# A change to a kernel

A Trainium2 kernel in raw Bass. Each change is traced through the code before it is run; then its result is given, and at the end why.

## The inputs

From the reference program:

~~~python
kernel_name = 'mk_sandwich_d1_jaxref_r8_e04fa8'
_drawn_inputs = setup_inputs
def setup_inputs(seed: int=0):
    np.random.seed(seed)
    _w = jnp.asarray
    def _L0_attn_setup():
        import jax, jax.numpy as jnp
        import numpy as np
        DIM = 256
        HIDDEN = 256
        HEADS = 4
        HD = HIDDEN // HEADS
        EPS = 1e-06
        BATCH = 4
        SEQ = 256
        key = jax.random.key(seed)
        k0, k1, k2, k3 = jax.random.split(key, 4)
        s = 0.02
        x = jax.random.normal(k0, (BATCH, SEQ, DIM), dtype=jnp.float32)
        W_in = jax.random.normal(k1, (HIDDEN, DIM), dtype=jnp.float32) * s
        W_gate = jax.random.normal(k2, (4 * HIDDEN, HIDDEN), dtype=jnp.float32) * s
        b_gate = jnp.zeros((4 * HIDDEN,), dtype=jnp.float32)
        rms_w = jnp.ones((HD,), dtype=jnp.float32)
        W_out = jax.random.normal(k3, (DIM, HIDDEN), dtype=jnp.float32) * s
        return {'x': x, 'W_in': W_in, 'W_gate': W_gate, 'b_gate': b_gate, 'rms_w': rms_w, 'W_out': W_out}
    _L0_attn_in = _L0_attn_setup()
    def _L0_ffn_setup():
        import jax, jax.numpy as jnp
        import numpy as np
        ALPHA = 1.702
        LIMIT = 7.0
        TOP_K = 4
        B, S, H = (1, 128, 256)
        E, D = (16, 256)
        key = jax.random.key(seed)
        ks = jax.random.split(key, 7)
        s = 0.02
        return {'hidden_states': jax.random.normal(ks[0], (B, S, H), dtype=jnp.float32), 'router_weight': jax.random.normal(ks[1], (E, H), dtype=jnp.float32) * s, 'router_bias': jax.random.normal(ks[2], (E,), dtype=jnp.float32) * s, 'gate_up_proj': jax.random.normal(ks[3], (E, H, 2 * D), dtype=jnp.float32) * s, 'gate_up_proj_bias': jax.random.normal(ks[4], (E, 2 * D), dtype=jnp.float32) * s, 'down_proj': jax.random.normal(ks[5], (E, D, H), dtype=jnp.float32) * s, 'down_proj_bias': jax.random.normal(ks[6], (E, H), dtype=jnp.float32) * s}
    _L0_ffn_in = _L0_ffn_setup()
    _d = {'L0_attn_x': _L0_attn_in['x'], 'L0_attn_W_in': _L0_attn_in['W_in'], 'L0_attn_W_gate': _L0_attn_in['W_gate'], 'L0_attn_b_gate': _L0_attn_in['b_gate'], 'L0_attn_rms_w': _L0_attn_in['rms_w'], 'L0_attn_W_out': _L0_attn_in['W_out'], 'L0_ffn_router_weight': _L0_ffn_in['router_weight'], 'L0_ffn_router_bias': _L0_ffn_in['router_bias'], 'L0_ffn_gate_up_proj': _L0_ffn_in['gate_up_proj'], 'L0_ffn_gate_up_proj_bias': _L0_ffn_in['gate_up_proj_bias'], 'L0_ffn_down_proj': _L0_ffn_in['down_proj'], 'L0_ffn_down_proj_bias': _L0_ffn_in['down_proj_bias']}
    _x0 = _d['L0_attn_x']
    _d['L0_attn_x'] = jax.random.normal(jax.random.fold_in(jax.random.key(seed), 1), (16, 256, 256), dtype=_x0.dtype)
    del _x0
    return _d
def setup_inputs(seed=0):
    import zlib
    import numpy as np
    out = dict(_drawn_inputs(seed))
    spreads = {'L0_attn_b_gate': (0.0, 0.1), 'L0_attn_rms_w': (1.0, 0.2)}
    factors = {}
    for name, (base, spread) in spreads.items():
        noise = np.random.default_rng([zlib.crc32(name.encode()), seed]).standard_normal(out[name].shape)
        drawn = base * np.exp(spread * noise) if base else spread * noise
        out[name] = jnp.asarray(drawn.astype(out[name].dtype))
    for name, factor in factors.items():
        out[name] = (out[name] * factor).astype(out[name].dtype)
    return out
~~~

## The kernel

This version passes the check below. Parts that the changes do not touch are left out, as marked.

~~~python
import concourse.bass as bass
from concourse import mybir
from contextlib import ExitStack
import math
import numpy as np
P = 128
BATCH, SEQ, DIM = 16, 256, 256
TOKENS = BATCH * SEQ
HEADS, HD = 4, 64
PAIRS = 2
KT = DIM // P
BLK = 512
BT = BLK // P
NBLK = TOKENS // BLK
NTILE = TOKENS // P
GATES = 4 * DIM
CHUNKS = GATES // P
E, TOPK, FF = 16, 4, 256
# ... lines 19 to 21 left out
ZROWS = TOKENS * TOPK
TILES = -(-(ZROWS + E * (P - 1)) // P)
UN = 8
# ... lines 25 to 28 left out
TURNS = -(-TILES // UN)
TILES = TURNS * UN
HELD = 12
SPARE = TILES - ZROWS // P
# ... lines 33 to 35 left out
LN_EPS, RMS_EPS = 1e-5, 1e-6
MAGIC = float(0x5F3759DF)
SUMS = 2
PART = 1024
PARTS_GU, PARTS_DN = E * KT * 2 * FF // PART, E * KT * DIM // PART
PARTS = PARTS_GU + PARTS_DN
LATE = 6
AHEAD = 3
# ... lines 44 to 46 left out
C_IDENT, C_HALF, C_IOTA, C_BASE, C_DEST, C_SEL = 0, 128, 130, 146, 162, 178
# ... lines 48 to 80 left out
        self.eng, self.sem, self.n, self.turn = eng, sem, 0, 0
# ... lines 82 to 98 left out
def build(nc, x, w_in, w_gate, b_gate, rms_w, w_out, w_router, b_router, w_gu, b_gu, w_dn, b_dn,
# ... lines 100 to 105 left out
    ds = bass.ds
    ctx = ExitStack()
    with ctx:
        def sb(name, shape, dt=f32):
            return ctx.enter_context(nc.sbuf_tensor(name, shape, dt))
        def sem(name):
            return ctx.enter_context(nc.semaphore(name))
        routed = nc.dram_tensor("routed", [PAD0 + SPARE * P, ROW], f32, kind="Internal").ap()
        neg_mem = nc.dram_tensor("neg_mem", [E, 2 * FF], f32, kind="Internal").ap()
        bias_mem = nc.dram_tensor("bias_mem", [E, 2 * FF], f32, kind="Internal").ap()
        routed16 = routed.bitcast(f16)
        pairs = routed.rearrange("r (c two) -> (r c) two", two=2)
        sums = [nc.dram_tensor(f"sums{a}", [TOKENS + (E + SPARE) * P, DIM], f32, kind="Internal").ap() for a in range(SUMS)]
        X = sb("X", [P, NTILE, DIM])
        W = sb("W", [P, (PARTS + AHEAD) * PART])
# ... lines 121 to 126 stand in the diff
        tab_m = sb("tab_m", [1, TILES], i32)
        tab_pad = sb("tab_pad", [1, E], i32)
        small = sb("small", [P, 1024])
        arena = sb("arena", [P, 11552])
        PS = ctx.enter_context(nc.psum_tensor("PS", [P, 8, 512], f32))
        W16 = W[:, :].bitcast(f16)
        KBf = W[:, 0:B_LEN]
        last_rows = w_gu[P - 1:P, :].rearrange("o (e k x) -> o e k x", e=E, k=KT)[:, :, KT - 1, :]
        ident = K[:, C_IDENT:C_IDENT + P]
        triB, oneB = KB[:, B_TRI:B_TRI + P], KB[:, B_ONE:B_ONE + P]
        at = [0]
        def cut(n, parts=P):
            lo = at[0]
            at[0] += n
            assert at[0] <= 11552
            return arena[0:parts, lo:lo + n]
        WcT = cut(KT * GATES).rearrange("p (k g) -> p k g", k=KT)
        WoT = cut(PAIRS * DIM).rearrange("p (k g) -> p k g", k=PAIRS)
        WrT = cut(KT * E).rearrange("p (k g) -> p k g", k=KT)
        xn = cut(BT * DIM).rearrange("p (j d) -> p j d", j=BT)
        xT = cut(KT * BLK).rearrange("p (k t) -> p k t", k=KT)
        stage = at[0]
        g_o = [cut(PAIRS * BLK).rearrange("p (k t) -> p k t", k=PAIRS) for _ in range(2)]
        cell = [cut(PAIRS * BLK).rearrange("p (k t) -> p k t", k=PAIRS) for _ in range(2)]
        WgT = arena[:, stage:stage + KT * GATES].rearrange("p (k g) -> p k g", k=KT)
        WiT = arena[:, stage + KT * GATES:stage + KT * GATES + KT * DIM].rearrange("p (k g) -> p k g", k=KT)
        g_i, g_c, csq, g_f, cn, hT, yn, x2T = [
            W[:, n * PART:(n + 1) * PART].rearrange("p (k t) -> p k t", k=k)
# ... lines 155 to 164 stand in the diff
        at[0] = 0
        xrow = [cut(DIM).bitcast(f16) for _ in range(UN)]
        xq = [cut(DIM).bitcast(f16).rearrange("p (k t) -> p k t", k=2 * KT) for _ in range(NX)]
        meta = [cut(2) for _ in range(MU)]
        identY = cut(P)
        xT16 = PS[:, 3, 0:DIM].bitcast(f16)
        ah, al = [[cut(DIM // 2).bitcast(f16).rearrange("p (k t) -> p k t", k=KT) for _ in range(2)]
                  for _ in range(2)]
        up, glu = [[cut(FF) for _ in range(2)] for _ in range(2)]
        sg, act_ = [[cut(FF) for _ in range(NB)] for _ in range(2)]
# ... lines 175 to 185 stand in the diff
            sat[0] += n
            assert sat[0] <= 1024
            v = small[0:parts, lo:lo + n]
            return v if dt == f32 else v.bitcast(dt)
        bG = tiny(CHUNKS)
        rmsw = tiny(1)
        r_sub = tiny(E)
        mv1 = tiny(NTILE * 2).rearrange("p (j s) -> p j s", s=2)
        r1 = tiny(NTILE)
        nv, na, nb_, ny = tiny(NTILE), tiny(NTILE), tiny(NTILE), tiny(NTILE)
        st2 = tiny(BT * 6).rearrange("p (j s) -> p j s", s=6)
        mv2 = tiny(BT * 2).rearrange("p (j s) -> p j s", s=2)
        mv3 = tiny(BT * 2).rearrange("p (j s) -> p j s", s=2)
        mr1 = tiny(NTILE)
        rs = tiny(BT + BT * HEADS)
        r2, mr2, mr3 = tiny(BT), tiny(BT), tiny(BT)
        rT = tiny(P, parts=BT * HEADS)
        top = tiny(BT * 8).rearrange("p (j s) -> p j s", s=8)
        topi = tiny(BT * 8, u32).rearrange("p (j s) -> p j s", s=8)
        logit = tiny(BT * E).rearrange("p (j s) -> p j s", s=E)
        topf = tiny(BT * TOPK).rearrange("p (j s) -> p j s", s=TOPK)
# ... lines 207 to 212 stand in the diff
        cnt_i = tiny(1, i32, parts=E)
        ssq = tiny(PARTS)
        peak, peak_all, expo = tiny(1), tiny(1), tiny(1, i32)
        w_scale = [tiny(1), tiny(1)]
        gu_one, gu_inv, act_scale, y_inv = tiny(1), tiny(1), tiny(1), tiny(1)
        gu_hi, gu_lo, glu_hi, tanh_scale = tiny(1), tiny(1), tiny(1), tiny(1)
        oh = sb("oh", [P, BT, TOPK, E])
        prod = sb("prod", [P, BT, TOPK, E])
        ident16 = sb("ident16", [P, P], f16)
        slot_e = sb("slot_e", [P, BT, E])
        chosen = sb("chosen", [P, BT, E], bf16)
        before = sb("before", [P, E], bf16)
        mstep = sb("mstep", [P, E])
        ended = xT[0:E, 0, 0:TILES]
        rowf = xT[0:1, 1, 0:TILES]
        erow = xT[0:1, 1, 256:256 + TILES]
        s_const, s_w, s_moe, s_gate = sem("s_const"), sem("s_w"), sem("s_moe"), sem("s_gate")
        s_last = sem("s_last")
        s_late, squared, peak_ready, peak_mm = sem("s_late"), sem("squared"), sem("peak_ready"), sem("peak_mm")
        scale_ready, high_done, low_done = sem("scale_ready"), sem("high_done"), sem("low_done")
        s_x = [sem(f"s_x{b}") for b in range(2)]
# ... lines 234 to 240 stand in the diff
        u_ready = sem("u_ready")
        cell_ready, csq_ready, ms_mm = sem("cell_ready"), sem("csq_ready"), sem("ms_mm")
        rms_ready, rT_mm, rT_ready, rb_mm = sem("rms_ready"), sem("rT_mm"), sem("rT_ready"), sem("rb_mm")
        cn_ready, tanh_ready, h_ready = sem("cn_ready"), sem("tanh_ready"), sem("h_ready")
        y_mm, r2_ready, yn_ready = sem("y_mm"), sem("r2_ready"), sem("yn_ready")
        r1_ready, r3_ready = sem("r1_ready"), sem("r3_ready")
# ... lines 247 to 255 left out
        x_in = [sem(f"x_in{u}") for u in range(UN)]
        x_mm, xq_ready, ident16_ready = sem("x_mm"), sem("xq_ready"), sem("ident16_ready")
        meta_in = [sem(f"meta_in{u}") for u in range(MU)]
        identY_ready = sem("identY_ready")
        gu_mm = sem("gu_mm")
        sg_ready, act_ready = sem("sg_ready"), sem("act_ready")
# ... lines 262 to 273 stand in the diff
        def steps(eng, step, link=None, per=0):
            for s in range(3):
                step(s, s)
# ... lines 277 to 286 left out
        def held(table, top, eng, first, n):
            _, values = nc.values_load_multi_w_load_instructions(
# ... lines 289 to 308 left out
        def _(sp):
# ... lines 310 to 312 left out
            sp.sem_inc(y2_ready, 2)
            def load_x(b):
                sp.dma_start(X[:, BT * b:BT * (b + 1), :], x_v[:, BT * b:BT * (b + 1), :]).then_inc(s_x[b % 2], 16)
# ... lines 316 to 327 left out
            sp.dma_start(brow, b_gu).then_inc(s_w, 16)
            sp.dma_start(nrow, last_rows.rearrange("o e x -> (o e) x")).then_inc(nrow_in, 16)
            sp.dma_start(r_sub, w_router[P - 1:P, KT - 1, :].to_broadcast([P, E])).then_inc(s_w, 16)
# ... lines 331 to 340 stand in the diff
            sp.dma_start(bias_mem, brow).then_inc(bias_out, 16)
            sp.wait_ge(nrow_ready, 1)
            sp.dma_start(neg_mem, nrow).then_inc(nrow_out, 16)
            def load_weights(lo, hi, done):
                w, first = (w_gu, 0) if lo < PARTS_GU else (w_dn, PARTS_GU)
                sp.dma_start(W[:, (lo + AHEAD) * PART:(hi + AHEAD) * PART],
                             w[:, (lo - first) * PART:(hi - first) * PART]).then_inc(done, 16)
# ... lines 348 to 351 left out
            sp.wait_ge(minus_done, 16 * E)
            sp.wait_ge(bias_out, 16)
# ... lines 354 to 365 stand in the diff
            sp.wait_ge(tab_ready, 1)
            pad = K[:, C_PAD - DIM:C_SPARE]
            for e in range(E):
                first = sp.value_load(tab_pad[0:1, e:e + 1], min_val=e * REGION, max_val=e * REGION + TOKENS)
                sp.dma_start(routed[ds(first, P), :], pad).then_inc(pad_sent, 16)
# ... lines 371 to 374 left out
            for j in range(TILES):
                if len(rows_at) == j:
                    rows_at += held(tab_row, PAD0 + (SPARE - 1) * P, mybir.EngineType.SP, j, min(HELD, TILES - j))
                    pairs_at += held(tab_m, (PAD0 + (SPARE - 1) * P) * (ROW // 2) + DIM // 2 + E - 1,
                                     mybir.EngineType.SP, j, min(HELD, TILES - j))
                u = j % UN
                if j >= UN:
                    sp.wait_ge(x_mm, j + 1 - UN)
                sp.dma_start(xrow[u], routed16[ds(rows_at[j], P), 0:2 * DIM]).then_inc(x_in[u], 16)
                if j >= MU:
                    sp.wait_ge(y_sent[u], 16 * (j // UN - 1))
                sp.dma_start(meta[j % MU], pairs[ds(pairs_at[j], P, ROW // 2), :]).then_inc(meta_in[j % MU], 16)
# ... lines 387 to 394 stand in the diff
            mm = nc.tensor.matmul
            pe.wait_ge(s_gate, 16 * 2)
            for n in range(2):
                for m in range(KT):
                    for k in range(KT):
                        last = mm(PS[:, 2 * n + m, :], WiT[:, k, m * P:(m + 1) * P],
                                  WgT[:, k, n * 512:(n + 1) * 512], start=(k == 0), stop=(k == KT - 1))
                    last.then_inc(wc_mm, 1)
            def transposes_x(t):
                pe.wait_ge(xn_ready, t + 1)
                for k in range(KT):
                    for j in range(BT):
                        last = nc.tensor.transpose(PS[:, k, j * P:(j + 1) * P], xn[:, j, k * P:(k + 1) * P], ident)
# ... lines 408 to 424 left out
            def rms_transpose(t):
                pe.wait_ge(rms_ready, t + 1)
                nc.tensor.transpose(PS[0:BT * HEADS, 6, P:2 * P], rs[:, BT:BT + BT * HEADS], ident).then_inc(rT_mm, 1)
# ... lines 428 to 472 left out
            def peaks(which):
                pe.wait_ge(peak_ready, which + 1)
                nc.tensor.transpose(PS[:, 2, which * P:(which + 1) * P], spread[which], ident).then_inc(peak_mm, 1)
            def step(s, s0, i=None):
                new, mid, old = on(s0, 0), on(s0, 1), on(s0, 2)
# ... lines 478 to 507 left out
            mm(PS[0:E, 1, 0:1], before[:, :], KB[:, B_ONE:B_ONE + 1], start=True, stop=True).then_inc(cnt_mm, 1)
            pe.wait_ge(nt_ready, 1)
            mm(PS[0:E, 2, 0:1], K[0:E, C_TRI16:C_TRI16 + E], nt_col, start=True, stop=True).then_inc(end_mm, 1)
            pe.wait_ge(cmp_ready, 1)
            mm(PS[0:1, 3, 0:TILES], K[0:E, C_TRI16 + E - 1:C_TRI16 + E], ended, start=True, stop=True)
            mm(PS[0:1, 4, 0:TILES], dl_col, ended, start=True, stop=True).then_inc(tab_mm, 1)
# ... lines 514 to 516 left out
            def row_transposes(j):
                pe.wait_ge(x_in[j % UN], 16 * (j // UN + 1))
# ... lines 519 to 539 left out
            def down(j, e):
                pe.wait_ge(y2_ready, j + 1)
# ... lines 542 to 545 left out
                for k in range(KT):
                    hi, lo = [w[:, h * PART // 2 + k * DIM:h * PART // 2 + (k + 1) * DIM] for h in range(2)]
                    mm(acc, ah[j % 2][:, k, :], hi, start=(k == 0), stop=False)
                    mm(acc, ah[j % 2][:, k, :], lo, start=False, stop=False)
                    last = mm(acc, al[j % 2][:, k, :], hi, start=False, stop=(k == KT - 1))
                last.then_inc(y2_mm, 1)
            def tile_step(j, new, old):
                if j + 1 < TILES:
                    row_transposes(j + 1)
                if 0 <= j - A_LAG < TILES:
                    act_transposes(j - A_LAG)
                if j >= D_LAG:
                    down(j - D_LAG, old)
                if j < TILES:
                    gate_up(j, new)
            pe.wait_ge(ident16_ready, 1)
# ... lines 562 to 597 stand in the diff
                return nc.scalar.activation(o, i, ACT.Copy, **kw)
            for n in range(2):
                for m in range(KT):
                    act.wait_ge(wc_mm, 2 * n + m + 1)
                    copy(WcT[:, m, n * 512:(n + 1) * 512], PS[:, 2 * n + m, :]).then_inc(wc_copy, 1)
            def evac_x(t):
                for k in range(KT):
                    act.wait_ge(xT_mm, 2 * t + (k + 1))
                    copy(xT[:, k, :], PS[:, k, :]).then_inc(xT_ready, 1)
            def gate_chunk(t, c, s0):
# ... lines 608 to 615 left out
                nc.scalar.activation((g_c, g_i, g_f, g_o[s0 % 2])[kind][:, q, :], PS[:, 2 + c % 2, :],
                                     ACT.Exp if kind == 1 else ACT.Tanh, bias=bG[:, c:c + 1],
                                     scale=1.0 if kind < 2 else 0.5).then_inc(gate_act, 1)
                if c == 5:
                    act.wait_ge(gate_act, 8 * t + 6)
                    copy(g_f, g_f, bias=0.5, scale=0.5).then_inc(f_ready, 1)
            def norm_x(t):
                for j in range(BT):
                    n = ds(BT * t + j, 1)
# ... lines 625 to 632 stand in the diff
                                                ACT.Identity, bias=mr3[:, j:j + 1], scale=rs[:, j:j + 1])
                last.then_inc(x2_ready, 1)
            def row_high(t, par):
                act.wait_ge(x2_ready, t + 1)
                act.wait_ge(rows_free, t + 1)
                copy(rows16[par][:, :, 0:DIM], x2, scale=float(2 ** X_BITS)).then_inc(hi_ready, 1)
            def square(t, par, later):
                act.wait_ge(cell_ready, t + 1)
                if later:
                    act.wait_ge(ms_mm, t)
                nc.scalar.activation(csq, cell[par], ACT.Square).then_inc(csq_ready, 1)
            def rms_row(t):
                act.wait_ge(rT_mm, t + 1)
                copy(rT, PS[0:BT * HEADS, 6, P:2 * P]).then_inc(rT_ready, 1)
            def tanh_c(t):
                act.wait_ge(cn_ready, t + 1)
                nc.scalar.activation(cn, cn, ACT.Tanh, scale=rmsw).then_inc(tanh_ready, 1)
# ... lines 650 to 656 stand in the diff
                last.then_inc(yn_ready, 1)
            def evac_x2(t):
                for k in range(KT):
                    act.wait_ge(x2T_mm, 2 * t + (k + 1))
                    copy(x2T[:, k, :], PS[:, k, :]).then_inc(x2T_ready, 1)
# ... lines 662 to 664 left out
            def squares(c):
                act.wait_ge(squared, c + 1)
                nc.scalar.activation(junk, source(c), ACT.Square, accum_out=ssq[:, ds(c, 1)]).then_inc(squared, 1)
            def high(c, down):
                act.wait_ge(low_done, c + 1)
                hi, lo = halves(c, down)
                nc.scalar.activation(hi, source(c).rearrange("p (e x) -> p e x", e=2 if down else 1), ACT.Copy,
                                     scale=w_scale[down]).then_inc(high_done, 1)
            def step(s, s0, i=None):
                new, mid, old = on(s0, 0), on(s0, 1), on(s0, 2)
# ... lines 675 to 678 left out
                for c in range(CHUNKS):
                    if c == 4 and old:
                        evac_x2(s - 2)
                    if c == 4 and mid:
                        tanh_c(s - 1)
                    if c == 0 and mid:
# ... lines 685 to 699 stand in the diff
                        norm_x(s + 1)
# ... lines 701 to 713 stand in the diff
                    if c == 5 and s0 == NBLK + 1:
                        for part in range(6, EARLY_SPLIT):
                            high(part, 0)
# ... lines 717 to 740 left out
            def evac_row(j):
# ... lines 742 to 744 left out
                copy(xq[j % NX].rearrange("p k t -> p (k t)"), xT16).then_inc(xq_ready, 1)
            def tile_step(j):
                if j + 1 < TILES:
                    evac_row(j + 1)
                if 0 <= j - A_LAG < TILES:
                    t = j - A_LAG
                    act.wait_ge(aT_mm, t + 1)
                    copy(ah[t % 2], PS[:, 4 + t % 2, 0:FF].rearrange("p (k t) -> p k t", k=KT),
                         scale=act_scale).then_inc(ah_ready, 1)
                if j >= D_LAG:
                    t = j - D_LAG
                    u = t % UN
                    act.wait_ge(meta_in[t % MU], 16 * (t // MU + 1))
                    if t >= UN:
                        act.wait_ge(y_sent[u], 16 * (t // UN))
                    act.wait_ge(y2_mm, t + 1)
                    copy(yb[u], PS[:, 6 + t % 2, 0:DIM], scale=wgt[t % MU]).then_inc(y2_ready, 1)
                if j < TILES:
                    act.wait_ge(gu_mm, j + 1)
# ... lines 764 to 805 stand in the diff
                pool.wait_ge(s, n)
                if not isinstance(n, int):
                    pool.nop(nofuse=True)
            def scatter(t):
# ... lines 810 to 812 left out
                pool.wait_ge(lo_ready, t + 1)
# ... lines 814 to 825 left out
            for e in range(E):
                pool.dma_start(W[:, (e + AHEAD) * PART:(e + AHEAD + 1) * PART].rearrange("p (k x) -> p k x", k=KT),
                               neg_mem[e:e + 1, :].unsqueeze(1).to_broadcast([P, KT, 2 * FF]),
                               accum_op=ALU.add).then_inc(minus_done, 16)
            for t in range(NBLK):
                scatter(t)
            for j in range(TILES):
                u = j % UN
                pool.wait_ge(meta_in[j % MU], 16 * (j // MU + 1))
                if j == 0:
                    pool.wait_ge(zero_sent, 16 * SUMS)
                pool.wait_ge(y2_ready, j + 3)
                if j >= SUMS:
# ... lines 839 to 844 stand in the diff
            L = Link(dve, v_link)
            def newton(w, o, last=None):
                a, b, y, s = na[:, 0:w], nb_[:, 0:w], ny[:, 0:w], nv[:, 0:w]
                L(v.tensor_scalar(a.bitcast(i32), s.bitcast(i32), 1, None, ALU.logical_shift_right))
                L(v.tensor_scalar(y.bitcast(i32), a.bitcast(i32), -1.0, MAGIC, ALU.mult, ALU.add))
                for n in range(3):
                    L(v.tensor_tensor(a, y, y, ALU.mult))
                    L(v.scalar_tensor_tensor(b, a, -0.5, s, ALU.mult, ALU.mult))
                    (last if last and n == 2 else L)(
# ... lines 854 to 859 stand in the diff
                L(last, True)
                for j in range(BT):
                    last = v.bn_aggr(mv2[:, j, :], st2[:, j, :])
                L(last)
                L(v.tensor_copy(mv1[:, ds(place, BT), :], mv2))
            def norms_x(lo, hi):
                L(v.tensor_scalar(nv[:, 0:hi - lo], mv1[:, lo:hi, 1], LN_EPS, None, ALU.add))
                newton(hi - lo, r1[:, lo:hi])
                v.scalar_tensor_tensor(mr1[:, lo:hi], mv1[:, lo:hi, 0], -1.0, r1[:, lo:hi], ALU.mult,
                                       ALU.mult).then_inc(r1_ready, 1)
# ... lines 870 to 873 left out
            v.tensor_scalar(bG[:, 4:8], bG[:, 4:8], 0.5, None, ALU.mult).then_inc(half_b, 1)
            v.tensor_tensor(WrT[:, 0, :], WrT[:, 0, :], r_sub, ALU.subtract).then_inc(wr_ready, 1)
            v.tensor_tensor(WrT[0:P - 1, 1, :], WrT[0:P - 1, 1, :], r_sub[0:P - 1, :], ALU.subtract).then_inc(wr_ready, 1)
            v.tensor_scalar(brow[:, FF:2 * FF], brow[:, FF:2 * FF], 1.0, None, ALU.add).then_inc(brow_ready, 1)
            dve.wait_ge(nrow_in, 16)
            v.tensor_scalar(nrow, nrow, -1.0, None, ALU.mult).then_inc(nrow_ready, 1)
            dve.wait_ge(s_const, 32)
            v.tensor_copy(ident16[:, :], ident).then_inc(ident16_ready, 1)
# ... lines 882 to 893 left out
            def scan(t, par):
# ... lines 895 to 898 left out
                for q in range(PAIRS):
                    for b in range(BLK // SEQ):
                        w = slice(b * SEQ, (b + 1) * SEQ)
                        last = v.tensor_tensor_scan(cell[par][:, q, w], g_f[:, q, w], g_i[:, q, w], 0.0,
                                                    ALU.mult, ALU.add)
                last.then_inc(cell_ready, 1)
            def stats(src, mv, eps):
                dve.nop(nofuse=True)
                for j in range(BT):
                    last = v.bn_stats(st2[:, j, :], src(j))
                L(last, True)
                for j in range(BT):
                    last = v.bn_aggr(mv[:, j, :], st2[:, j, :])
                L(last)
                L(v.tensor_scalar(nv[:, 0:BT], mv[:, :, 1], eps, None, ALU.add))
            def residual(t):
# ... lines 915 to 921 stand in the diff
                    L(v.memset(nv[:, 0:BT], 1.0))
                if mid:
                    dve.wait_ge(ms_mm, t + 1)
                    L(v.tensor_scalar(nv[:, BT:BT + BT * HEADS], PS[:, 6, 0:BT * HEADS], 1.0 / HD, RMS_EPS,
                                      ALU.mult, ALU.add))
# ... lines 927 to 929 left out
                    newton(BT + BT * HEADS, rs, done)
                else:
                    newton(BT, rs[:, 0:BT])
                if old:
                    v.scalar_tensor_tensor(mr3, mv3[:, :, 0], -1.0, rs[:, 0:BT], ALU.mult, ALU.mult).then_inc(r3_ready, 1)
# ... lines 935 to 937 left out
            def y_norm(done=r2_ready):
                a, b, y, x = na[:, 0:BT], nb_[:, 0:BT], ny[:, 0:BT], nv[:, 0:BT]
                n = L.send(v.tensor_scalar(a.bitcast(i32), x.bitcast(i32), 1, None, ALU.logical_shift_right))
                yield
                L.wait(n)
                n = L.send(v.tensor_scalar(y.bitcast(i32), a.bitcast(i32), -1.0, MAGIC, ALU.mult, ALU.add))
                for turn in range(3):
                    yield
                    L.wait(n)
                    n = L.send(v.tensor_tensor(a, y, y, ALU.mult))
                    yield
                    L.wait(n)
                    n = L.send(v.scalar_tensor_tensor(b, a, -0.5, x, ALU.mult, ALU.mult))
                    yield
                    L.wait(n)
                    n = L.send(v.scalar_tensor_tensor(r2 if turn == 2 else y, b, 1.5, y, ALU.add, ALU.mult))
                yield
                L.wait(n)
                v.scalar_tensor_tensor(mr2, mv2[:, :, 0], -1.0, r2, ALU.mult, ALU.mult).then_inc(done, 1)
            def scale_cell(t, par):
                dve.wait_ge(rb_mm, t + 1)
                v.tensor_tensor(cn, cell[par], PS[:, 4:6, :], ALU.mult).then_inc(cn_ready, 1)
            def hidden(t, par):
                dve.wait_ge(tanh_ready, t + 1)
                v.scalar_tensor_tensor(hT, g_o[par], 1.0, cn, ALU.add, ALU.mult).then_inc(h_ready, 1)
            JK = [P, BT, TOPK, E]
            def choose(t, par):
# ... lines 965 to 977 left out
                with nc.allow_low_precision("counts up to four are exact in bfloat16"):
                    v.tensor_reduce(chosen[:, :, :], oh[:, :, :, :].rearrange("p j k e -> p j e k"), AX,
                                    ALU.add).then_inc(chosen_ready, 1)
            def row_low(t, par):
                dve.wait_ge(hi_ready, t + 1)
                v.scalar_tensor_tensor(rows16[par][:, :, DIM:2 * DIM], x2, float(2 ** X_BITS),
                                       rows16[par][:, :, 0:DIM], ALU.mult, ALU.subtract).then_inc(lo_ready, 1)
            def row_tails(t, par):
# ... lines 986 to 988 left out
                def total(o):
                    return L.send(v.tensor_reduce(o, prod[:, :, :, :].rearrange("p j k e -> p j e k"), AX, ALU.add))
# ... lines 991 to 1013 left out
            def slots(t, par):
# ... lines 1015 to 1022 left out
                v.tensor_tensor(before[:, :], before[:, :], mstep[:, :], ALU.add).then_inc(before_ready, 1)
# ... lines 1024 to 1029 left out
            def scales(which):
# ... lines 1031 to 1033 left out
                v.tensor_copy(spread[which], peak.to_broadcast([P, P])).then_inc(peak_ready, 1)
# ... lines 1035 to 1052 left out
                else:
                    power(w_scale[1], -1, 205)
                    L(power(y_inv, 1, 49 - A_BITS))
                    v.tensor_scalar(identY, ident, y_inv, None, ALU.mult).then_inc(identY_ready, 1)
                dve.sem_inc(scale_ready, 1)
            def low(c, down):
# ... lines 1059 to 1061 left out
                v.scalar_tensor_tensor(lo, source(c).rearrange("p (e x) -> p e x", e=2 if down else 1), w_scale[down],
                                       hi, ALU.mult, ALU.subtract).then_inc(low_done, 1)
            def step(s, s0, i=None):
                mid, old = on(s0, 1), on(s0, 2)
                pm, po = (s0 - 1) % 2, s0 % 2
# ... lines 1067 to 1074 left out
                if on(s0, 3):
                    list(row_tails(s - 3, pm))
# ... lines 1077 to 1083 left out
                if mid:
                    scale_cell(s - 1, pm)
                    if on(s0, 3):
                        slots(s - 3, pm)
# ... lines 1088 to 1094 stand in the diff
                if mid:
# ... lines 1096 to 1101 stand in the diff
                    list(row_tails(s - 2, po))
                    slots(s - 2, po)
            steps(dve, step, L, PER_TURN)
            dve.wait_ge(cnt_mm, 1)
            L(v.tensor_tensor(tab_pad[:, :], PS[0:1, 0, 0:E], K[0:1, C_BASE:C_BASE + E], ALU.add))
            L(v.tensor_scalar(cnt_i, PS[0:E, 1, 0:1], float(P - 1), None, ALU.add))
            L(v.tensor_scalar(cnt_i, cnt_i, 7, None, ALU.logical_shift_right))
            L(v.tensor_copy(nt_col, cnt_i))
            v.tensor_scalar(dl_col, nt_col, -float(P), float(REGION), ALU.mult, ALU.add).then_inc(nt_ready, 1)
# ... lines 1111 to 1113 left out
            v.tensor_scalar(ended, K[0:E, C_TILE:C_TILE + TILES], end_col, None, ALU.is_ge).then_inc(cmp_ready, 1)
# ... lines 1115 to 1123 left out
            v.scalar_tensor_tensor(tab_m[:, :], rowf, float(ROW // 2), erow, ALU.mult, ALU.add).then_inc(tab_ready, 1)
# ... lines 1125 to 1130 left out
            def a_low(j):
                dve.wait_ge(ah_ready, j + 1)
                v.scalar_tensor_tensor(al[j % 2], PS[:, 4 + j % 2, 0:FF].rearrange("p (k t) -> p k t", k=KT),
                                       act_scale, ah[j % 2], ALU.mult, ALU.subtract).then_inc(al_ready, 1)
            def tile_step(j):
                if 0 <= j - A_LAG < TILES:
                    a_low(j - A_LAG)
                if j < TILES:
                    b = j % NB
                    acc = PS[:, j % 3, :]
                    dve.wait_ge(sg_ready, j + 1)
                    L.send(v.tensor_scalar(up[j % 2], acc[:, FF:2 * FF], gu_hi, gu_lo, ALU.min, ALU.max))
# ... lines 1143 to 1171 stand in the diff
    a = {n: np.asarray(inputs[n]) for n in inputs}
    def tiles_of(w):
        return np.ascontiguousarray(w.reshape(-1, P, w.shape[-1]).transpose(1, 0, 2))
    order = (3, 0, 1, 2)
    wg = a["L0_attn_W_gate"].reshape(PAIRS, 2, 4, HD, DIM)[:, :, order].transpose(2, 0, 1, 3, 4).reshape(GATES, DIM)
    bg = a["L0_attn_b_gate"].reshape(PAIRS, 2, 4, HD)[:, :, order].transpose(2, 0, 1, 3).reshape(CHUNKS, P)
    gu = a["L0_ffn_gate_up_proj"].reshape(E, KT, P, FF, 2).transpose(2, 0, 1, 4, 3)
    dn = a["L0_ffn_down_proj"].reshape(E, KT, P, DIM).transpose(2, 0, 1, 3)
    cst, cstb = constants()
    arrays = {
        "x": np.ascontiguousarray(a["L0_attn_x"].reshape(TOKENS, DIM)),
# ... lines 1183 to 1203 left out
~~~

## The check

Each version is built for the chip and then run in the instruction-level simulator with its race detector on. The run must end, and the outputs must be finite and agree with the reference within bounds. A version can fail by a data race, a semaphore race, a deadlock, NaN or inf, wrong values, a read of memory that it has not written, or a refusal by the build. The simulator fills memory that was never written with NaN and refuses most reads of bytes that still belong to an earlier tile.

## Change 1, to the kernel above

~~~diff
--- before.py
+++ after.py
@@ -121,6 +121,7 @@
         K = sb("K", [P, C_LEN])
         KB = sb("KB", [P, B_LEN], bf16)
         Wd = sb("Wd", [P, NTILE, E])
+        x2_own = sb("x2_own", [P, PART])
         Bdn = sb("Bdn", [E, DIM])
         tab_row = sb("tab_row", [1, TILES], i32)
         tab_e = sb("tab_e", [1, TILES], i32)
@@ -155,10 +156,10 @@
             for n, k in zip((0, 1, *range(PARTS + AHEAD - LATE, PARTS + AHEAD)), (PAIRS,) * 6 + (BT, KT))]
         spread = [arena[:, stage - KT * BLK - BT * DIM + 2 * FF + n * P:
                         stage - KT * BLK - BT * DIM + 2 * FF + (n + 1) * P] for n in range(2)]
-        x2 = yn
+        x2 = x2_own[:, :].rearrange("p (j d) -> p j d", j=BT)
         brow = arena[0:E, stage + 4 * PART:stage + 4 * PART + 2 * FF]
         nrow = arena[0:E, stage + 5 * PART:stage + 5 * PART + 2 * FF]
-        zero = arena[:, stage + 5 * PART + 2 * FF:stage + 5 * PART + 2 * FF + DIM]
+        zero = W[:, 2 * PART:2 * PART + DIM]
         junk = cut(PART // 2).bitcast(bf16)
         rows = [cut(BT * ROW).rearrange("p (j d) -> p j d", j=BT) for _ in range(2)]
         rows16 = [r.bitcast(f16) for r in rows]
@@ -175,11 +176,8 @@
         yb = [cut(DIM) for _ in range(UN)]
         dst = [m[:, 0:1].bitcast(u32) for m in meta]
         wgt = [m[:, 1:2] for m in meta]
-        zz, yz = [[W[:, n * PART:(n + 1) * PART].rearrange("p (u d) -> p u d", u=BT) for n in (m, m + 1)]
-                  for m in (SUMS * NBLK, SUMS * NBLK + 2)]
-        sT = [cut(BT * P, E) for _ in range(2)]
-        ws = [cut(BT * E).rearrange("p (j e) -> p j e", j=BT) for _ in range(2)]
-        zin = [W[:, n * PART:(n + 1) * PART].rearrange("p (u d) -> p u d", u=BT) for n in range(SUMS * NBLK)]
+        sT = [W[0:E, (NBLK * PART + g * BLK):(NBLK * PART + (g + 1) * BLK)] for g in range(NBLK)]
+        z = [W[:, n * PART:(n + 1) * PART].rearrange("p (u d) -> p u d", u=BT) for n in range(NBLK)]
         sat = [0]
         def tiny(n, dt=f32, parts=P):
             lo = sat[0]
@@ -207,6 +205,9 @@
         wexp = tiny(BT * TOPK).rearrange("p (j s) -> p j s", s=TOPK)
         wsum = tiny(BT)
         dest = tiny(BT)
+        st4 = tiny(2 * BT * 6).rearrange("p (j s) -> p j s", s=6)
+        mv4 = tiny(2 * BT * 2).rearrange("p (j s) -> p j s", s=2)
+        r4, mr4 = [[tiny(2 * BT) for _ in range(2)] for _ in range(2)]
         slotf = tiny(BT * TOPK).rearrange("p (j s) -> p j s", s=TOPK)
         slot = [tiny(BT * TOPK, i32) for _ in range(2)]
         nt_col, dl_col, end_col = [tiny(1, parts=E) for _ in range(3)]
@@ -234,7 +235,7 @@
         nrow_in, nrow_ready, nrow_out, minus_done = sem("nrow_in"), sem("nrow_ready"), sem("nrow_out"), sem("minus_done")
         bias_in, bias_out, brow_ready = sem("bias_in"), sem("bias_out"), sem("brow_ready")
         s_down, wr_ready = sem("s_down"), sem("wr_ready")
-        hi_ready, lo_ready = sem("hi_ready"), sem("lo_ready")
+        hi_ready, lo_ready, one_ready = sem("hi_ready"), sem("lo_ready"), sem("one_ready")
         wc_mm, wc_copy, half_b, kb_ready = sem("wc_mm"), sem("wc_copy"), sem("half_b"), sem("kb_ready")
         xn_ready, xT_mm, xT_ready = sem("xn_ready"), sem("xT_mm"), sem("xT_ready")
         gate_mm, gate_act, f_ready = sem("gate_mm"), sem("gate_act"), sem("f_ready")
@@ -262,12 +263,12 @@
         aT_mm, ah_ready, al_ready, y2_mm = sem("aT_mm"), sem("ah_ready"), sem("al_ready"), sem("y2_mm")
         y2_ready = sem("y2_ready")
         y_sent = [sem(f"y_sent{u}") for u in range(UN)]
-        z_in = [sem(f"z_in{n}") for n in range(SUMS * NBLK)]
-        zero_ready, zero_sent = sem("zero_ready"), sem("zero_sent")
-        zz_ready, z_mm = sem("zz_ready"), sem("z_mm")
+        z_in = [sem(f"z_in{n}") for n in range(NBLK)]
+        z2_in = [sem(f"z2_in{n}") for n in range(NBLK)]
+        zero_ready, zero_sent, x1_sent = sem("zero_ready"), sem("zero_sent"), sem("x1_sent")
         sT_mm, sT_ready = sem("sT_mm"), sem("sT_ready")
-        rz_ready, yz_ready, yo_ready = sem("rz_ready"), sem("yz_ready"), sem("yo_ready")
-        out_sent, ws_ready, bias_mm = sem("out_sent"), sem("ws_ready"), sem("bias_mm")
+        bias_mm, t_ready, rz_ready, yz_ready = sem("bias_mm"), sem("t_ready"), sem("rz_ready"), sem("yz_ready")
+        out_sent = sem("out_sent")
         block = ctx.enter_context(nc.Block())
         x_v = x.rearrange("(n p) d -> p n d", p=P)
         out_v = out.rearrange("(n p) d -> p n d", p=P)
@@ -331,10 +332,6 @@
             for b in range(2, NBLK):
                 sp.wait_ge(s_x[b % 2], 16 * (b // 2))
                 load_x(b)
-            sp.wait_ge(zero_ready, 1)
-            for a in range(SUMS):
-                sp.dma_start(sums[a][0:TOKENS, :].rearrange("(n p) d -> p n d", p=P),
-                             zero.unsqueeze(1).to_broadcast([P, NTILE, DIM])).then_inc(zero_sent, 16)
             sp.dma_start(Bdn[:, :], b_dn).then_inc(s_moe, 16)
             sp.wait_ge(kb_ready, 1)
             sp.wait_ge(brow_ready, 1)
@@ -354,12 +351,23 @@
             sp.dma_start(W[P - 1:P, AHEAD * PART:(AHEAD + PARTS_GU) * PART]
                          .rearrange("o (e k x) -> o e k x", e=E, k=KT)[:, :, KT - 1, :],
                          bias_mem.rearrange("(o e) x -> o e x", o=1)).then_inc(bias_in, 16)
+            sp.wait_ge(zero_ready, 1)
+            for a in range(SUMS):
+                sp.dma_start(sums[a][0:TOKENS, :].rearrange("(n p) d -> p n d", p=P),
+                             zero.unsqueeze(1).to_broadcast([P, NTILE, DIM])).then_inc(zero_sent, 16)
             spare = routed[PAD0:PAD0 + SPARE * P, :].rearrange("(k p) d -> p k d", p=P)
             sp.dma_start(spare[:, :, 0:ROW - 2], K[:, C_PAD - DIM:C_SPARE - 2].unsqueeze(1).to_broadcast([P, SPARE, ROW - 2])).then_inc(pad_sent, 16)
             sp.dma_start(spare[:, :, ROW - 2:ROW], K[:, C_SPARE:C_TILE].rearrange("p (k d) -> p k d", d=2)).then_inc(pad_sent, 16)
+            def store_x1(t):
+                sp.wait_ge(r3_ready, t + 1)
+                sp.dma_start(out_v[:, BT * t:BT * (t + 1), :], X[:, BT * t:BT * (t + 1), :]).then_inc(x1_sent, 16)
+            for t in range(NBLK - 2):
+                store_x1(t)
             sp.wait_ge(y_mm, NBLK)
             for c in range(PARTS - LATE, PARTS - 2, 2):
                 load_weights(c, c + 2, s_late)
+            store_x1(NBLK - 2)
+            store_x1(NBLK - 1)
             sp.wait_ge(log_mm, NBLK)
             sp.wait_ge(lo_ready, NBLK)
             load_weights(PARTS - 2, PARTS, s_last)
@@ -387,8 +395,7 @@
             for u in range(UN):
                 sp.wait_ge(y_sent[u], 16 * TURNS)
             for g in range(NBLK):
-                for a in range(SUMS):
-                    sp.dma_start(zin[SUMS * g + a], sums[a][BLK * g:BLK * (g + 1), :].rearrange("(u p) d -> p u d", p=P)).then_inc(z_in[SUMS * g + a], 16)
+                sp.dma_start(z[g], sums[0][BLK * g:BLK * (g + 1), :].rearrange("(u p) d -> p u d", p=P)).then_inc(z_in[g], 16)
             sp.wait_ge(out_sent, 16 * NBLK)
         @block.tensor
         def _(pe):
@@ -562,36 +569,26 @@
             row_transposes(0)
             tiles(tile_step, mybir.EngineType.PE)
             def transpose_weights(g):
-                pe.wait_ge(ws_ready, g + 1)
                 if g >= 2:
                     pe.wait_ge(sT_ready, g - 1)
                 for u in range(BT):
-                    last = nc.tensor.transpose(PS[0:E, g % 2, u * P:(u + 1) * P], ws[g % 2][:, u, :], ident)
+                    last = nc.tensor.transpose(PS[0:E, 6 + g % 2, u * P:(u + 1) * P], Wd[:, BT * g + u, :], ident)
                 last.then_inc(sT_mm, 1)
             def biases(g):
                 pe.wait_ge(sT_ready, g + 1)
                 if g >= 3:
-                    pe.wait_ge(yz_ready, g - 2)
+                    pe.wait_ge(t_ready, g - 2)
                 for u in range(BT):
-                    last = mm(PS[:, 2 + 2 * (g % 3) + u // 2, (u % 2) * DIM:(u % 2 + 1) * DIM],
-                              sT[g % 2][:, u * P:(u + 1) * P], Bdn[:, :], start=(u % 2 == 0), stop=False)
+                    last = mm(PS[:, 2 * (g % 3) + u // 2, (u % 2) * DIM:(u % 2 + 1) * DIM],
+                              sT[g][:, u * P:(u + 1) * P], Bdn[:, :], start=True, stop=True)
                 last.then_inc(bias_mm, 1)
-            def add_sums(g):
-                pe.wait_ge(zz_ready, g + 1)
-                for h in range(2):
-                    last = mm(PS[:, 2 + 2 * (g % 3) + h, :], identY, zz[g % 2][:, 2 * h:2 * h + 2, :].rearrange("p u d -> p (u d)"),
-                              start=False, stop=True)
-                last.then_inc(z_mm, 1)
             pe.wait_ge(identY_ready, 1)
             transpose_weights(0)
             transpose_weights(1)
-            biases(0)
             for g in range(NBLK):
+                biases(g)
                 if g + 2 < NBLK:
                     transpose_weights(g + 2)
-                if g + 1 < NBLK:
-                    biases(g + 1)
-                add_sums(g)
         @block.scalar
         def _(act):
             def copy(o, i, **kw):
@@ -625,8 +622,10 @@
                     last = nc.scalar.activation(xn[:, j, :], X[:, n, :].rearrange("p n d -> p (n d)"), ACT.Identity,
                                                 bias=mr1[:, n], scale=r1[:, n])
                 last.then_inc(xn_ready, 1)
-            def norm_x1(t):
+            def norm_x1(t, later):
                 act.wait_ge(r3_ready, t + 1)
+                if later:
+                    act.wait_ge(lo_ready, t)
                 for j in range(BT):
                     last = nc.scalar.activation(x2[:, j, 0:DIM - 1],
                                                 X[:, ds(BT * t + j, 1), 0:DIM - 1].rearrange("p n d -> p (n d)"),
@@ -650,7 +649,7 @@
             def norm_y(t, later):
                 act.wait_ge(r2_ready, t + 1)
                 if later:
-                    act.wait_ge(lo_ready, t)
+                    act.wait_ge(r3_ready, t)
                 for j in range(BT):
                     last = nc.scalar.activation(yn[:, j, :], PS[:, 4 + j // 2, (j % 2) * DIM:(j % 2 + 1) * DIM],
                                                 ACT.Identity, bias=mr2[:, j:j + 1], scale=r2[:, j:j + 1])
@@ -685,15 +684,16 @@
                         square(s - 1, (s0 - 1) % 2, s0 > 1)
                     if c == CHUNKS - 1 and s0 == NBLK:
                         act.wait_ge(scale_ready, 1)
+                        act.wait_ge(zero_sent, 16 * SUMS)
                         for part in range(4):
                             high(part, 0)
-                    if c == CHUNKS - 1 and mid:
-                        norm_y(s - 1, s0 > 1)
                     if c == CHUNKS - 1 and on(s0, -1):
                         act.wait_ge(gate_mm, 8 * s + 8)
                         evac_x(s + 1)
                     if new:
                         gate_chunk(s, c, s0)
+                    if c == CHUNKS - 1 and mid:
+                        norm_y(s - 1, s0 > 1)
                     if c == 1 and on(s0, -1):
                         if s0 < 2:
                             act.wait_ge(r1_ready, s0 + 2)
@@ -701,13 +701,12 @@
                     if c == 3 and mid:
                         rms_row(s - 1)
                     if c == 3 and old:
-                        norm_x1(s - 2)
+                        norm_x1(s - 2, s0 > 2)
                     if c == 4 and s0 == NBLK + 1:
                         for part in (4, 5):
                             high(part, 0)
                     if c == 5 and old:
                         if s0 == 2:
-                            act.wait_ge(zero_sent, 16 * SUMS)
                             act.wait_ge(bias_in, 16)
                         row_high(s - 2, s0 % 2)
                         weights_exp(s - 2)
@@ -764,42 +763,22 @@
                     nc.scalar.activation(sg[j % NB], PS[:, j % 3, 0:FF], ACT.Tanh, scale=tanh_scale).then_inc(sg_ready, 1)
             evac_row(0)
             tiles(tile_step)
-            def store(g):
-                act.wait_ge(yo_ready, g + 1)
-                act.dma_start(out_v[:, ds(BT * g, BT), :], X[:, ds(BT * g, BT), :]).then_inc(out_sent, 16)
-            def stage_weights(g):
-                if g >= 2:
-                    act.wait_ge(sT_mm, g - 1)
-                copy(ws[g % 2], Wd[:, BT * g:BT * (g + 1), :]).then_inc(ws_ready, 1)
             def evac_weights(g):
                 act.wait_ge(sT_mm, g + 1)
-                if g >= 2:
-                    act.wait_ge(bias_mm, g - 1)
-                copy(sT[g % 2], PS[0:E, g % 2, :]).then_inc(sT_ready, 1)
+                copy(sT[g], PS[0:E, 6 + g % 2, :]).then_inc(sT_ready, 1)
             def norm_z(g):
-                act.wait_ge(rz_ready, g + 1)
-                if g >= 2:
-                    act.wait_ge(yo_ready, g - 1)
+                act.wait_ge(rz_ready, g // 2 + 1)
+                n, m = (g // 2) % 2, (g % 2) * BT
                 for u in range(BT):
-                    last = nc.scalar.activation(
-                        yz[g % 2][:, u, :], PS[:, 2 + 2 * (g % 3) + u // 2, (u % 2) * DIM:(u % 2 + 1) * DIM],
-                        ACT.Identity, bias=mr2[:, u:u + 1], scale=r2[:, u:u + 1])
+                    last = nc.scalar.activation(z[g][:, u, :], z[g][:, u, :], ACT.Identity,
+                                                bias=mr4[n][:, m + u:m + u + 1], scale=r4[n][:, m + u:m + u + 1])
                 last.then_inc(yz_ready, 1)
-            for g in range(2):
-                stage_weights(g)
-            for g in range(2):
+            for g in range(4):
                 evac_weights(g)
-            for g in range(2, 4):
-                stage_weights(g)
             for g in range(NBLK):
                 norm_z(g)
-                if g + 2 < NBLK:
-                    evac_weights(g + 2)
                 if g + 4 < NBLK:
-                    stage_weights(g + 4)
-                if g >= 1:
-                    store(g - 1)
-            store(NBLK - 1)
+                    evac_weights(g + 4)
         @block.gpsimd
         def _(pool):
             def wait(s, n):
@@ -839,6 +818,16 @@
                     pool.wait_ge(y_sent[(j - SUMS) % UN], 16 * ((j - SUMS) // UN + 1))
                 pool.indirect_dma_start(sums[j % SUMS], bass.IndirectOffsetOnAxis(ap=dst[j % MU], axis=0),
                                         yb[u], None, compute_op=ALU.add).then_inc(y_sent[u], 16)
+            for u in range(UN):
+                pool.wait_ge(y_sent[u], 16 * TURNS)
+            for g in range(NBLK):
+                pool.wait_ge(z_in[g], 16)
+                pool.dma_start(z[g], sums[1][BLK * g:BLK * (g + 1), :].rearrange("(u p) d -> p u d", p=P),
+                               accum_op=ALU.add).then_inc(z2_in[g], 16)
+            pool.wait_ge(x1_sent, 16 * NBLK)
+            for g in range(NBLK):
+                pool.wait_ge(yz_ready, g + 1)
+                pool.dma_start(out_v[:, BT * g:BT * (g + 1), :], z[g], accum_op=ALU.add).then_inc(out_sent, 16)
         @block.vector
         def _(dve):
             v = nc.vector
@@ -854,6 +843,7 @@
                         v.scalar_tensor_tensor(y if n < 2 else o, b, 1.5, y, ALU.add, ALU.mult))
             v.memset(zero, 0.0).then_inc(zero_ready, 1)
             v.memset(before[:, :], 0.0).then_inc(before_ready, 1)
+            v.memset(x2[:, :, DIM - 1:DIM], 1.0).then_inc(one_ready, 1)
             def stats_x(place):
                 for j in range(BT):
                     last = v.bn_stats(st2[:, j, :], X[:, ds(place + j, 1), :].rearrange("p n d -> p (n d)"))
@@ -915,7 +905,6 @@
                 Xb = X[:, ds(BT * t, BT), :]
                 dve.wait_ge(yn_ready, t + 1)
                 L(v.tensor_tensor(Xb, Xb, yn, ALU.add))
-                v.memset(x2[:, :, DIM - 1:DIM], 1.0)
                 stats(lambda j: X[:, ds(BT * t + j, 1), :].rearrange("p n d -> p (n d)"), mv3, LN_EPS)
             def block_norms(t, mid, old):
                 if not old:
@@ -1088,7 +1077,6 @@
                     hidden(s - 1, pm)
                 if old:
                     choose(s - 2, po)
-                    row_low(s - 2, po)
                 if s0 == NBLK:
                     for c in range(2):
                         low(c, 0)
@@ -1096,6 +1084,8 @@
                     y_stats(s - 1)
                 if mid:
                     list(y_norm())
+                if old:
+                    row_low(s - 2, po)
                 if s0 == NBLK:
                     low(2, 0)
                 if s0 == NBLK + 1:
@@ -1143,29 +1133,31 @@
                     L(v.scalar_tensor_tensor(glu[j % 2], sg[b], 1.0, acc[:, 0:FF], ALU.add, ALU.mult))
                     v.scalar_tensor_tensor(act_[b], glu[j % 2], glu_hi, up[j % 2], ALU.min, ALU.mult).then_inc(act_ready, 1)
             tiles(tile_step)
-            def sum_two(g):
-                for a in range(SUMS):
-                    dve.wait_ge(z_in[SUMS * g + a], 16)
-                if g >= 2:
-                    dve.wait_ge(z_mm, g - 1)
-                v.tensor_tensor(zz[g % 2], zin[SUMS * g], zin[SUMS * g + 1], ALU.add).then_inc(zz_ready, 1)
-            def add_z(g):
-                dve.wait_ge(yz_ready, g + 1)
-                Xb = X[:, BT * g:BT * (g + 1), :]
-                v.tensor_tensor(Xb, Xb, yz[g % 2], ALU.add).then_inc(yo_ready, 1)
-            for g in range(2):
-                sum_two(g)
-            for g in range(NBLK):
-                dve.wait_ge(z_mm, g + 1)
-                if g >= 1:
-                    dve.wait_ge(yz_ready, g)
-                stats(lambda j: PS[:, 2 + 2 * (g % 3) + j // 2, (j % 2) * DIM:(j % 2 + 1) * DIM], mv2, LN_EPS)
-                list(y_norm(rz_ready))
-                if g + 2 < NBLK:
-                    sum_two(g + 2)
-                if g >= 1:
-                    add_z(g - 1)
-            add_z(NBLK - 1)
+            def total(g):
+                dve.wait_ge(z_in[g], 16)
+                dve.wait_ge(z2_in[g], 16)
+                dve.wait_ge(bias_mm, g + 1)
+                return v.scalar_tensor_tensor(z[g].rearrange("p u d -> p (u d)"), z[g].rearrange("p u d -> p (u d)"), y_inv,
+                                              PS[:, 2 * (g % 3):2 * (g % 3) + 2, :].rearrange("p b x -> p (b x)"),
+                                              ALU.mult, ALU.add).then_inc(t_ready, 1)
+            def two_groups(p):
+                for h in range(2):
+                    total(2 * p + h)
+                dve.wait_ge(t_ready, 2 * p + 2)
+                for h in range(2):
+                    for u in range(BT):
+                        last = v.bn_stats(st4[:, BT * h + u, :], z[2 * p + h][:, u, :])
+                L(last)
+                for u in range(2 * BT):
+                    last = v.bn_aggr(mv4[:, u, :], st4[:, u, :])
+                L(last)
+                L(v.tensor_scalar(nv[:, 0:2 * BT], mv4[:, :, 1], LN_EPS, None, ALU.add))
+                if p >= 2:
+                    dve.wait_ge(yz_ready, 2 * p - 2)
+                newton(2 * BT, r4[p % 2])
+                v.scalar_tensor_tensor(mr4[p % 2], mv4[:, :, 0], -1.0, r4[p % 2], ALU.mult, ALU.mult).then_inc(rz_ready, 1)
+            for p in range(NBLK // 2):
+                two_groups(p)
 def kernel(**inputs):
     import concourse.bacc as bacc
     from concourse.bass_utils import run_bass_kernel_spmd
~~~

### Trace

1. Hunks in order.
- `x2_own` [128,1024] f32 added; `x2` leaves W slot 25 (`yn`); `zero` moves to W columns 2048..2303.
- `zz`, `yz`, `ws`, `zin` go; `sT[g]` is W columns 8192+512g on 16 partitions; `z[g]` is W slots 0..7.
- `st4`, `mv4`, `r4`, `mr4` in `small`; semaphores `one_ready`, `z2_in`, `x1_sent`, `t_ready` added; `ws_ready`, `zz_ready`, `z_mm`, `yo_ready` removed.
- SP: zero stores later, new `store_x1`, one z load per g.
- PE: weight transposes go to banks 6 and 7 and lose the `ws_ready` wait; `biases` use banks 0..5; `add_sums` gone.
- ACT: `norm_x1`/`norm_y` waits swapped, `norm_y` after `gate_chunk`, `zero_sent` wait moved, tail rewritten.
- Pool: accumulating loads of `sums[1]`, accumulating stores to `out`.
- DVE: one memset of x2's last column, `row_low` later, new `total` and `two_groups`.

2. Space. PARTS = 16 + 8 = 24, so W is 27 × 4096 = 110592 bytes. X is 32768, arena 46208, small 4096, Wd 2048, x2_own 4096, oh and prod 2048, Bdn 1024, ident16 256, slot_e 256, chosen 128, before 32, mstep 64. That is 203616 bytes. With TILES = 144 the three tables take 1728 and tab_pad 64: 205408. The usable figure is about 208 KiB = 212992. K and KB have left-out lengths, so 7584 bytes remain for them and the total cannot be formed exactly. K needs roughly 178 + 256 + spare and tile columns, under 4 KiB, and KB under 1 KiB by its named parts, so it probably fits.

3. `small`: the cuts before the change sum to 8+1+16+64+32+128+24+8+8+32+20+12+128+32+32+64+16+16+4+4+16+32+3+1+24+3+2+8 = 738. The new ones are 48+16+16+16 = 96, giving 834, below 1024. The arena only shrinks.

4. `zero` in slot 2. Does a weight part overwrite it before the store has read it? Loads start at slot AHEAD = 3. The first reuse comes from the in-place conversion at `s0 == NBLK`, where `act.wait_ge(zero_sent, 16 * SUMS)` now stands ahead of `high(0..3)`. SP issues those stores after `bias_out` and `minus_done`, which need no step beyond those that `bias_in` already needed. No cycle is visible.

5. x2's column 255. Nobody in the printed lines waits on `one_ready`. The memset is an early DVE instruction; `r3_ready` comes from a later one, VectorE is strict FIFO, and ACT waits `r3_ready` before raising `x2_ready`. ACT writes only `0:DIM - 1`, and x2 no longer shares bytes with `yn`. The ones therefore survive.

6. x2 reuse: `norm_x1(t)` for t = 1 waits `lo_ready` 1, so `row_low(0)` has read; `evac_x2(0)` on ACT had waited for `x2T_mm` 2, covering PE. For `yn`, `norm_y(t)` waits `r3_ready` t; for t = 1 that is `residual(0)` finished. Step 8's `row_low` sits behind `y_norm`, which needs only PE's y matmul and not `lo_ready`. These orders hold.

7. `store_x1(0..5)` precedes the wait on `y_mm` 8; t = 6 and 7 follow the late loads, so the loads of parts 18..21 do not wait for `r3_ready` 8. X(t) is final after `residual(t)`, which runs before `r3_ready`. Pool waits `x1_sent` 128, the full total of eight DMAs, before accumulating into `out`. Closed by `pool.wait_ge(x1_sent, 16 * NBLK)`.

8. End of the PE tile stream. Removed: `pe.wait_ge(ws_ready, g + 1)`. That semaphore came from ACT's `stage_weights`, issued after ACT's whole `tiles(tile_step)`, so it also told PE that ACT had finished reading PSUM. What remains before the first transpose is `pe.wait_ge(identY_ready, 1)`, satisfied before tile work; the `sT_ready` wait applies only for g ≥ 2.

9. Who still reads banks 6 and 7 then? ACT: `copy(yb[u], PS[:, 6 + t % 2, 0:DIM], ...)` after `act.wait_ge(y2_mm, t + 1)`. Last tiles: t = 142 reads bank 6, t = 143 reads bank 7. `y2_ready` starts at 2 by `sp.sem_inc(y2_ready, 2)`. `down(143)` waits for 144, meaning 142 copies done, t = 0..141. Copies 142 and 143 are not covered.

10. Could another wait cover copy 143? It can start only when `y2_mm` reaches 144, raised by the last matmul of `down(143)`. After that PE waits on nothing from ACT before `transpose_weights(0)` into `PS[0:E, 6, ...]` and `transpose_weights(1)` into `PS[0:E, 7, ...]`. So bank 7, partitions 0..15, columns 0..511 is written by PE with no order against ACT's read of partitions 0..127, columns 0..255. Copy 142 against bank 6 may be partly covered through `ah_ready`, depending on left-out lags; bank 7 needs no such value. The helper `tiles` is left out; an ending wait or barrier would be needed to change this, and no printed line suggests one, since the old tail had its own handshakes.

11. Does timing matter? The copy takes about (172+256)/1.2 ≈ 357 ns, and PE reaches bank 7 after four transposes. The page on PSUM in the Trainium skill says two engines on one bank and quadrant at once collide, without arbitration. The bytes overlap too, so yb for the last tile could be wrong.

12. Remaining tail. `biases(0)` into banks 0, 1 waits `sT_ready` 1, after ACT's tiles; DVE reads of accumulators ended before `act_ready` 144, needed for `down(143)`. `biases(3)` waits `t_ready` 1, the right bank pair. ACT evacuates 0..3, then `norm_z(0)` needs `bias_mm` 2: no deadlock. `z[g]` loads follow all `y_sent`, and sT columns 8192.. are written after `sT_mm`, behind PE's last weight reads. The odd-u `start=True` only clears bits of finished halves. In-place `total` reads one PSUM input; `bn_stats` waits `t_ready`; newton width is 8.

13. Weighing: step 10 is an unordered PE write against an ACT read in bank 7, present on every run because no semaphore links them. Space in step 2 is a lesser doubt. The forecast is a data race reported at the end of the tile loop, before any wrong output is compared.

Verdict before the run: it fails with a data race (chance of passing: 6 in 100).

### Result

The version failed with a data race.

~~~text
PsumBankConflict: PSUM bank conflict (core 0): PE WRITE(PS) and the earlier Activation READ(PS) both use PSUM bank 6, partitions 0-31, and nothing orders them: the earlier instruction is Activation instruction #867 and engine PE is only synchronized with Activation instructions through #866.
Prior Instruction I-17068 : ACT Activation wait:S[y2_mm]>=143 out=[dt.float32@arena_set+7584:[[11552, 128], [1, 256]]] in=[dt.float32@PS_set+3072:[[4096, 128], [1, 256]], 0, dt.float32@arena_set+2845:[[11552, 128], [1, 1]], 0] func=ActivationFunctionType.Copy  update:S[y2_ready]++1
Current Instruction I-14424 :  PE Matmult wait:S[identY_ready]>=1 out=[dt.float32@PS_set+3072:[[4096, 16], [1, 128]]] in=[dt.float32@K_set:[[1427, 128], [1, 128]], dt.float32@Wd_set:[[512, 128], [1, 16]]] start_tensor_calc=True stop_tensor_calc=True is_transpose=True tile_size=(128, 32) tile_position=(0, 0) 
~~~

## Trying a fix

Steps 8 to 10 found this fault. Activation #867, with `y2_mm` at least 143, is copy 142 of bank 6; PE is ordered only through #866, so bank 6 is open too, like bank 7. PE must wait for all 144 copies: with two initial increments, `y2_ready` reaches `TILES + 2`.

~~~diff
--- before.py
+++ after.py
@@ -584,4 +584,5 @@
                 last.then_inc(bias_mm, 1)
             pe.wait_ge(identY_ready, 1)
+            pe.wait_ge(y2_ready, TILES + 2)
             transpose_weights(0)
             transpose_weights(1)
~~~

`y2_ready` reaches 146 only after copies 142 and 143 have finished, so both transposes come after every tile read of banks 6 and 7. ACT needs nothing from the PE tail to finish those copies, and Pool already waits for the same total, so no cycle arises. No space is added. The remaining risk is a second fault in the rewritten tail or in the moved `x2` and `zero`, though their printed handshakes hold; a pass is likely. Chance of passing: 85 in 100.

The patched version passed the check.

The run confirms that `pe.wait_ge(y2_ready, TILES + 2)` cures the fault and that no second one showed; the patched version was not run on a chip. The wait gives up the overlap of `transpose_weights(0)` with copy 143, since bank 6 alone needs 145. The kept `identY_ready` wait guards no printed read. Moving `x2`, `zero` and `row_low` passed only as part of the whole.

## Why change 1 failed

The rule is that a PE write and a ScalarE read of one PSUM bank and quadrant must be ordered; the Trainium skill's PSUM page says that the hardware neither arbitrates nor stalls. Before the change, `ws_ready` came from `stage_weights`, after ACT's tile loop, and the first transposes used banks 0 and 1. An overlap on a chip would raise a collision error and could corrupt the last scaled outputs; the chip outcome was not run.

The trace in hindsight. Steps 8 to 10 decided it. Step 2 is false in "K needs roughly 178 + 256 + spare and tile columns, under 4 KiB": the message gives K 1427 columns, 5708 bytes, which leaves 1876 of the 7584 for KB. The build accepted the space. Step 10's "may be partly covered through `ah_ready`" is false for copy 142: the message shows no order for it. Bank 7, which steps 10 and 13 put first, is unordered by the same count but was not the pair reported. Step 10's guess about the left-out `tiles` is settled: it gives no ordering here. The patched version passed the check with the rest of the new tail unchanged.

To carry over. When a change removes a handshake or moves a PE write to another PSUM bank at a loop's end, count the last reader's semaphore against PE's last wait: a wait lagging two tiles behind leaves the last two reads uncovered unless another wait covers them.
